# A change to a kernel

A Trainium2 kernel in raw Bass. Each change is traced through the code before it is run; then its result is given, and at the end why.

## The inputs

The reference program's inputs, by name, type and shape:

~~~text
x: float32 [8, 128, 512]
ctx_4096: float32 [8, 128, 512]
mask_1x1xSxS2_bk0: bool [1, 1, 128, 128]
mask_Bx1x4096_ff1: float32 [8, 1, 512]
g_xattn: float32 [2]
g_ffn: float32 [2]
L0_xattn_Wq: float32 [512, 4096]
L0_xattn_Wk: float32 [512, 1024]
L0_xattn_Wv: float32 [512, 1024]
L0_xattn_Wo: float32 [4096, 512]
L0_ffn_W_base: float32 [512, 512]
L0_ffn_b_base: float32 [512]
L0_ffn_lora_A: float32 [16, 8, 512]
L0_ffn_lora_B: float32 [16, 512, 8]
L0_ffn_router_W: float32 [16, 512]
L0_ffn_router_b: float32 [16]
L0_ffn_domain_prior: float32 [16]
L0_ffn_active: int32 [4]
L1_xattn_Wq: float32 [64, 128]
L1_xattn_bq: float32 [64]
L1_xattn_Wk: float32 [64, 128]
L1_xattn_bk: float32 [64]
L1_xattn_Wv: float32 [64, 128]
L1_xattn_bv: float32 [64]
L1_xattn_Wo: float32 [128, 64]
L1_xattn_bo: float32 [128]
L1_ffn_W_gate: float32 [512, 8]
L1_ffn_b_gate: float32 [8]
L1_ffn_W_e: float32 [8, 512, 512]
L1_ffn_b_e: float32 [8, 512]
~~~

## The kernel

This version passes the check below. Parts that the changes do not touch are left out, as marked.

~~~python
from contextlib import ExitStack
import concourse.bass as bass
from concourse import mybir
F32 = mybir.dt.float32
F32R = mybir.dt.float32r
U8 = mybir.dt.uint8
I32 = mybir.dt.int32
ALU = mybir.AluOpType
ACT = mybir.ActivationFunctionType
AX = mybir.AxisListType
P = 128
B = 8
D = 512
KT = D // P
N = B * P
KV = 8
G = 4
# ... lines 18 to 22 left out
ET, RANK = 16, 8
H1, DH = 8, 8
E1 = H1 * DH
VA = DH + 1
PATCH = D // P
EX = 8
CREDIT = 4
INV_SQRT_DH = float(1.0 / DH**0.5)
def flamingo_gated_two_layers(nc, x, ctx, ctx_t, mask_tq, mask_b, g_xattn, g_ffn, wq0, wk0, wv0, wo0,
# ... lines 32 to 34 left out
    with ExitStack() as stack:
        def sem(name):
            return stack.enter_context(nc.semaphore(name))
# ... lines 38 to 56 left out
        X = sb("X", [P, B, D])
        at_xt = place[0]
        xt_hi = sb("xt_hi", [P, KT, N], F32R)
        xt_lo = sb("xt_lo", [P, KT, N], F32R)
        h = sb("h", [P, 2, D])
        ident = sb("ident", [P, P])
# ... lines 63 to 73 left out
        mean = sb("mean", [P, B])
        rstd = sb("rstd", [P, B])
# ... lines 76 to 78 left out
        iota = sb("iota", [P, ET])
# ... lines 80 to 90 left out
        wq1 = sb("wq1", [P, 2, P])
        wk1 = sb("wk1", [P, 2, P])
        wv1 = sb("wv1", [P, E1])
        wo1 = sb("wo1", [E1, P])
        bq1 = sb("bq1", [P, 2])
        bk1 = sb("bk1", [P, 2])
        bv1_b = sb("bv1_b", [P, E1])
        bo1_c = sb("bo1_c", [P, 1])
        aug = sb("aug", [P, 3])
        bq1a = sb("bq1a", [P, 2])
        bk1a = sb("bk1a", [P, 2])
        wo1g = sb("wo1g", [E1, P])
        bo1g = sb("bo1g", [P, 1])
        wg = sb("wg", [P, KT, EX])
        wg_hi = sb("wg_hi", [P, KT, EX], F32R)
        wg_lo = sb("wg_lo", [P, KT, EX], F32R)
        bg = sb("bg", [P, EX])
        lower = sb("lower", [P, EX, EX])
# ... lines 109 to 126 left out
        v_ones = sb("v_ones", [P, B, 2, P + 4])
        e_w = sb("e_w", [P, 2, G * P])
        attn = sb("attn", [P, 2, G * P])
# ... lines 130 to 157 left out
        assert place[0] <= at_2
# ... lines 159 to 164 left out
        assert place[0] <= at_2
# ... lines 166 to 178 left out
        o_n = sb("o_n", [P, 2, PATCH * E1])
        o_t = sb("o_t", [E1, B, D])
        t_c = sb("t_c", [P, 2, D])
        be_b = sb("be_b", [P, 2, D])
        gl = sb("gl", [P, B, EX])
        rank_a = sb("rank_a", [P, B, EX, EX])
        rank_b = sb("rank_b", [P, B, EX, EX])
        rank = sb("rank", [P, B, EX])
        sel = sb("sel", [P, B, EX])
        place[0] = at_xt
# ... lines 189 to 195 stand in the diff
        stat_ok, aggr_ok, eps_ok, rstd_ok = sem("stat_ok"), sem("aggr_ok"), sem("eps_ok"), sem("rstd_ok")
        h_ok, ht_mm, hth_ok, htl_ok = sem("h_ok"), sem("ht_mm"), sem("hth_ok"), sem("htl_ok")
        cth_ok, ctl_ok = sem("cth_ok"), sem("ctl_ok")
        wkh_ok, wkl_ok, wvh_ok, wvl_ok = sem("wkh_ok"), sem("wkl_ok"), sem("wvh_ok"), sem("wvl_ok")
        wqh_ok, wql_ok, wo_hi_ok, wo_lo_ok = sem("wqh_ok"), sem("wql_ok"), sem("wo_hi_ok"), sem("wo_lo_ok")
        kp_mm, vp_mm, qp_mm, rot_ok, rope_ok, v_ok = sem("kp_mm"), sem("vp_mm"), sem("qp_mm"), sem("rot_ok"), sem("rope_ok"), sem("v_ok")
        s_mm, th_ok, ex_ok, e_ok = sem("s_mm"), sem("th_ok"), sem("ex_ok"), sem("e_ok")
        pv_mm, rec_ok, at_ok, at_mm = sem("pv_mm"), sem("rec_ok"), sem("at_ok"), sem("at_mm")
        ah_ok, al_ok, wo_mm, x1_ok = sem("ah_ok"), sem("al_ok"), sem("wo_mm"), sem("x1_ok")
        wb_in, ar_in, lb_in = sem("wb_in"), sem("ar_in"), sem("lb_in")
        wbh_ok, wbl_ok, bbg_ok = sem("wbh_ok"), sem("wbl_ok"), sem("bbg_ok")
        z_mm, lg_ok, lgm_ok, lge_ok = sem("z_mm"), sem("lg_ok"), sem("lgm_ok"), sem("lge_ok")
        lgs_ok, lgi_ok, al2_ok, zw_ok = sem("lgs_ok"), sem("lgi_ok"), sem("al2_ok"), sem("zw_ok")
        zt_mm, zt_ok, yb_mm, y_mm, tb_ok, x2_ok = sem("zt_mm"), sem("zt_ok"), sem("yb_mm"), sem("y_mm"), sem("tb_ok"), sem("x2_ok")
        ctxs_in = [sem("ctxs_in0"), sem("ctxs_in1")]
        maskb_in, kz_ok, va_ok = sem("maskb_in"), sem("kz_ok"), sem("va_ok")
        hc_ok, mm_ok, mf_ok = sem("hc_ok"), sem("mm_ok"), sem("mf_ok")
        pq_mm, pq_ev, cv_ok, kb_ok = sem("pq_mm"), sem("pq_ev"), sem("cv_ok"), sem("kb_ok")
        s2_mm, mx_ok, sb_ok, p_ok = sem("s2_mm"), sem("mx_ok"), sem("sb_ok"), sem("p_ok")
        wo1_ok, ot_mm, ot_ev = sem("wo1_ok"), sem("ot_mm"), sem("ot_ev")
        pt_mm, pt_ok, pv2_mm, oi_ok, on_ok = sem("pt_mm"), sem("pt_ok"), sem("pv2_mm"), sem("oi_ok"), sem("on_ok")
        gelu_ok, c2_mm, tc_ok, x3_ok = sem("gelu_ok"), sem("c2_mm"), sem("tc_ok"), sem("x3_ok")
        we_in = [sem("we_in0"), sem("we_in1")]
# ... lines 219 to 225 stand in the diff
        def heads(t):
            return t.rearrange("p (a c) -> p a c", a=4)
        def bcast(t, n):
            return t.unsqueeze(1).to_broadcast([t.shape[0], n, t.shape[-1]])
        def start_counts(engine, semaphores):
            for s in semaphores:
                engine.sem_inc(s, CREDIT)
        block = stack.enter_context(nc.Block())
        @block.sync
        def _(sp):
            def load_wk(g):
                sp.dma_start(wk_raw[:, :, :], wk0.rearrange("(k p) (g n) -> g p k n", p=P, g=KV)[g]).then_inc(wk_in, 16)
            def load_wv(p):
                sp.dma_start(wv_raw[:, :, :], wv0.rearrange("(k p) (g n) -> g p k n", p=P, g=PAIRS)[p]).then_inc(wv_in, 16)
            def load_wq(g):
                sp.dma_start(wq_raw[:, :, :], wq0.rearrange("(k p) (g n) -> g p k n", p=P, g=KV)[g]).then_inc(wq_in, 16)
# ... lines 242 to 255 stand in the diff
                if g % 2 == 0:
                    sp.wait_ge(vp_mm, CREDIT + 2 * g)
                    load_wv(g // 2)
                sp.wait_ge(wo_lo_ok, CREDIT + G * g)
                load_wo(g)
                sp.wait_ge(qp_mm, CREDIT + 8 * g)
                load_wq(g)
            sp.wait_ge(qp_mm, CREDIT + 8 * KV)
            sp.dma_start(wb_raw[:, :, :], wbase_t.rearrange("(k p) n -> p k n", p=P)).then_inc(wb_in, 16)
            sp.dma_start(ar_raw[:, :, 0:P], lora_a_t.rearrange("(k p) n -> p k n", p=P)).then_inc(ar_in, 16)
            sp.dma_start(ar_raw[:, :, P:ZR], router_t.rearrange("(k p) n -> p k n", p=P)).then_inc(ar_in, 16)
            sp.dma_start(lb[:, :], lora_b).then_inc(lb_in, 16)
            sp.dma_start(bb[:, :], bbase.unsqueeze(0).to_broadcast([P, D])).then_inc(lb_in, 16)
            sp.wait_ge(x1_ok, CREDIT + B * KV)
            def load_ctx(b, j):
                sp.dma_start(ctx_s[:, j, :], ctx[b]).then_inc(ctxs_in[j], 16)
            load_ctx(0, 0)
            load_ctx(1, 1)
            for b in range(B):
                sp.dma_start(mask_bb[:, b, :], mask_b[b, 0:1, :].to_broadcast([P, D])).then_inc(maskb_in, 16)
            def load_expert(e, j):
                sp.dma_start(we_raw[:, j, :, :], we[e].rearrange("(k p) n -> p k n", p=P)).then_inc(we_in[j], 16)
                sp.dma_start(be_b[:, j, :], be[e].unsqueeze(0).to_broadcast([P, D])).then_inc(be_in[j], 16)
            sp.wait_ge(x2_ok, CREDIT + B)
            load_expert(0, 0)
            load_expert(1, 1)
            for b in range(2, B):
                sp.wait_ge(pq_mm, CREDIT + 5 * (b - 1))
                load_ctx(b, b % 2)
            for e in range(2, EX):
                sp.wait_ge(wel_ok, CREDIT + 4 * (e - 1))
                sp.wait_ge(td_ok, CREDIT + B * (e - 1))
                load_expert(e, e % 2)
            for b in range(B):
                sp.wait_ge(x4_ok, CREDIT + B * (EX - 1) + 1 + b)
                sp.dma_start(out[b], X[:, b, :]).then_inc(out_done, 16)
            sp.wait_ge(out_done, 16 * B)
        @block.gpsimd
        def _(gp):
            start_counts(gp, (ones_ok, eps_ok, rstd_ok, wkl_ok, wvl_ok, wql_ok, wo_lo_ok, rope_ok, wbl_ok, x2_ok, kz_ok,
                              va_ok, kb_ok, wel_ok))
            nc.gpsimd.memset(ln_eps[:, :], LN_EPS)
# ... lines 298 to 303 stand in the diff
                nc.gpsimd.tensor_copy(mean[:, bass.ds(b, 1)], mean_var[:, j, 0:1])
                gp.wait_ge(eps_ok, CREDIT + B * n + b + 1)
                nc.gpsimd.tensor_tensor(rstd[:, bass.ds(b, 1)], var_eps[:, j:j + 1], minus_half[:, 0:1], ALU.pow).then_inc(rstd_ok, 1)
            def lo_part(dst, raw, hi, done):
                nc.gpsimd.tensor_tensor(dst, raw, hi.bitcast(F32), ALU.subtract).then_inc(done, 1)
            def wk_split(g):
                gp.wait_ge(wkh_ok, CREDIT + g + 1)
                lo_part(wk_lo[:, :, :], wk_raw[:, :, :], wk_hi[:, :, :], wkl_ok)
            def wv_split(p):
                gp.wait_ge(wvh_ok, CREDIT + p + 1)
                lo_part(wv_lo[:, :, :], wv_raw[:, :, :], wv_hi[:, :, :], wvl_ok)
            def wq_split(g, k):
                gp.wait_ge(wqh_ok, CREDIT + KT * g + k + 1)
                lo_part(wq_lo[:, k, :], wq_raw[:, k, :], wq_hi[:, k, :], wql_ok)
            def wo_split(g, k):
                gp.wait_ge(wo_hi_ok, CREDIT + G * g + k + 1)
                lo_part(wo_lo[:, k, :], wo_raw[:, k, :], wo_hi[:, k, :], wo_lo_ok)
            def rope_sum(g, r):
                gp.wait_ge(rot_ok, CREDIT + 10 * g + r + 1)
                if r < 2:
                    dst = k_t[:, r * HALF:(r + 1) * HALF]
                else:
                    half, head = divmod(r - 2, G)
                    dst = q_t[:, head, half * HALF:(half + 1) * HALF]
                nc.gpsimd.tensor_tensor(dst, rot_a[:, r % 2, :], rot_b[:, r % 2, :], ALU.add).then_inc(rope_ok, 1)
            def group(g, p, odd, last=False):
# ... lines 330 to 333 left out
                if last:
                    for b in range(B):
                        row_scale(1, b, b % 2)
                        if b < KT:
                            gp.wait_ge(wbh_ok, CREDIT + b + 1)
                            lo_part(wb_lo[:, b, :], wb_raw[:, b, :], wb_hi[:, b, :], wbl_ok)
                        if b == KT:
                            gp.wait_ge(wbh_ok, CREDIT + KT + 1)
                            lo_part(ar_lo[:, :, :], ar_raw[:, :, :], ar_hi[:, :, :], wbl_ok)
                    return
                wk_split(g + 1)
                for k in range(KT):
                    wq_split(g + 1, k)
                if odd:
                    wv_split(p + 1)
# ... lines 349 to 361 stand in the diff
            group(KV - 2, PAIRS - 1, False)
            group(KV - 1, PAIRS - 1, True, last=True)
            nc.gpsimd.memset(k_blk[:, :, :, :, :, :], 0.0).then_inc(kz_ok, 1)
            gp.wait_ge(x1_ok, CREDIT + B * KV)
            nc.gpsimd.memset(v_aug[:, :, :, :, :], 1.0).then_inc(va_ok, 1)
            def mixed(b, j):
                gp.wait_ge(tb_ok, CREDIT + b + 1)
                nc.gpsimd.tensor_tensor(X[:, b, :], X[:, b, :], t_b[:, j, :], ALU.add).then_inc(x2_ok, 1)
            mixed(0, 0)
            with gp.Fori(0, (B - 2) // 2) as i:
                mixed(2 * i + 1, 1)
                row_scale(2, 2 * i, 0)
                mixed(2 * i + 2, 0)
                row_scale(2, 2 * i + 1, 1)
            mixed(B - 1, 1)
            row_scale(2, B - 2, 0)
            row_scale(2, B - 1, 1)
            def keys(b, j):
                gp.wait_ge(mf_ok, CREDIT + b + 1)
                for grp in range(2):
                    gp.wait_ge(pq_ev, CREDIT + 4 * b + grp + 1)
                    for hd in range(4):
                        part = slice(32 * hd, 32 * hd + 32)
                        last = nc.gpsimd.tensor_tensor(
                            k_blk[part, j, grp, :, hd, :], heads(k_raw[part, grp, :]), heads(m_full[part, j, :]), ALU.mult)
                    last.then_inc(kb_ok, 1)
            gp.wait_ge(kz_ok, CREDIT + 1)
            gp.wait_ge(rstd_ok, CREDIT + 3 * B)
            with gp.Fori(0, B // 2) as i:
                for j in range(2):
                    keys(2 * i + j, j)
            def expert_lo(e, j, k):
                gp.wait_ge(weh_ok, CREDIT + 4 * e + k + 1)
                lo_part(we_lo[j][:, k, :], we_raw[:, j, k, :], we_hi[j][:, k, :], wel_ok)
            def attended(b, j):
                gp.wait_ge(tc_ok, CREDIT + b + 1)
                nc.gpsimd.tensor_tensor(X[:, b, :], X[:, b, :], t_c[:, j, :], ALU.add).then_inc(x3_ok, 1)
# ... lines 399 to 401 left out
            with gp.Fori(0, (B - 2) // 2) as i:
                attended(2 * i + 1, 1)
                row_scale(3, 2 * i, 0)
                attended(2 * i + 2, 0)
                row_scale(3, 2 * i + 1, 1)
            attended(B - 1, 1)
            row_scale(3, B - 2, 0)
            row_scale(3, B - 1, 1)
            with gp.Fori(0, EX // 2 - 1) as i:
# ... lines 411 to 413 left out
                    expert_lo(2 * i + 2, 0, k)
            for k in range(KT):
                expert_lo(EX - 1, 1, k)
        @block.scalar
        def _(ac):
            small = [
# ... lines 420 to 433 stand in the diff
                ac.dma_start(dst, src).then_inc(consts_in, 16)
            start_counts(ac, (ot_ev, prep_a, gates_ok, hth_ok, cth_ok, wkh_ok, wvh_ok, wqh_ok, wo_hi_ok, v_ok, th_ok, ex_ok, ah_ok, wbh_ok,
                              lge_ok, zt_ok, pq_ev, p_ok, pt_ok, gelu_ok, weh_ok, r_ok))
            def hi_part(dst, raw, done):
                nc.scalar.activation(dst, raw, ACT.Copy).then_inc(done, 1)
            def wk_split(g):
                ac.wait_ge(wk_in, 16 * g + 16)
                hi_part(wk_hi[:, :, :], wk_raw[:, :, :], wkh_ok)
            def wv_split(p):
                ac.wait_ge(wv_in, 16 * p + 16)
                hi_part(wv_hi[:, :, :], wv_raw[:, :, :], wvh_ok)
            def wq_split(g, k):
                if k == 0:
                    ac.wait_ge(wq_in, 16 * g + 16)
                hi_part(wq_hi[:, k, :], wq_raw[:, k, :], wqh_ok)
            def wo_split(g, k):
                if k == 0:
# ... lines 451 to 480 stand in the diff
                if not odd and not first:
                    for t in range(4):
                        values(p, t)
                def weights(b):
                    bank = ps[:, 2 + b % 2, :]
                    ac.wait_ge(s_mm, CREDIT + B * g + b + 1)
                    nc.scalar.activation(bank, bank, ACT.Tanh, scale=LOGIT_SCALE / CAP).then_inc(th_ok, 1)
                    ac.wait_ge(th_ok, CREDIT + B * g + b + 1)
                    nc.scalar.activation(bank, bank, ACT.Exp, scale=CAP).then_inc(ex_ok, 1)
                weights(0)
                weights(1)
                for b in range(B):
# ... lines 493 to 496 left out
                    nc.scalar.activation(at_hi[:, b % 2, :], ps[:, 6, :], ACT.Copy).then_inc(ah_ok, 1)
# ... lines 498 to 505 left out
                    elif b == 0:
                        wk_split(g + 1)
                    elif b < 1 + KT:
                        wq_split(g + 1, b - 1)
                    elif b == 1 + KT and odd:
# ... lines 511 to 518 left out
            def row_hi(b, j):
                ac.wait_ge(ht_mm, CREDIT + B + b + 1)
                ac.wait_ge(yb_mm, CREDIT + b - 1)
                nc.scalar.activation(ht_hi[:, j, :], ps[:, j, :], ACT.Copy).then_inc(hth_ok, 1)
            def mix(b, j, more):
# ... lines 524 to 528 left out
                nc.scalar.activation(z_wt[:, j, :], ps[:, 6, 0:P], ACT.Copy).then_inc(zt_ok, 1)
            ac.wait_ge(ht_mm, CREDIT + B + 1)
            nc.scalar.activation(ht_hi[:, 0, :], ps[:, 0, :], ACT.Copy).then_inc(hth_ok, 1)
# ... lines 532 to 536 left out
            def proj_out(b, j, n):
                dst, bias = ((k_raw[:, 0, :], bk1a[:, 0:1]), (k_raw[:, 1, :], bk1a[:, 1:2]),
# ... lines 539 to 542 left out
                nc.scalar.activation(dst, ps[:, n % 2, :], ACT.Identity, bias=bias).then_inc(pq_ev, 1)
            def turned(b, u):
                ac.wait_ge(pt_mm, CREDIT + 8 * b + u + 1)
                ac.wait_ge(pv2_mm, CREDIT + 8 * b + u - 1)
                nc.scalar.activation(p_t[:, u % 2, :], ps[:, 4 + u % 2, :], ACT.Copy).then_inc(pt_ok, 1)
            def out_turned(b, j):
                ac.wait_ge(ot_mm, CREDIT + b + 1)
                nc.scalar.activation(o_t[:, b, :], ps[0:E1, 6 + j, :], ACT.Copy).then_inc(ot_ev, 1)
# ... lines 551 to 584 left out
            with ac.Fori(0, B // 2) as i:
                for j in range(2):
                    ac.wait_ge(ht_mm, CREDIT + 2 * B + 2 * i + j + 1)
                    nc.scalar.activation(xt_hi[:, :, bass.ds((2 * i + j) * P, P)], heads(ps[:, j, :]), ACT.Copy).then_inc(hth_ok, 1)
            def expert(e, j, more):
                for b in range(B):
# ... lines 591 to 596 left out
                    nc.scalar.activation(r_d[:, b % 2, :], t_d[:, b % 2, :], ACT.Relu, scale=sel[:, b, bass.ds(e, 1)]).then_inc(r_ok, 1)
            with ac.Fori(0, EX // 2 - 1) as i:
                for j in range(2):
                    expert(2 * i + j, j, True)
            expert(EX - 2, 0, True)
            expert(EX - 1, 1, False)
        @block.vector
        def _(ve):
            start_counts(ve, (wo1_ok, ctl_ok, prep_v, cap_ok, stat_ok, aggr_ok, h_ok, htl_ok, rot_ok, e_ok, rec_ok, at_ok, al_ok,
                              x1_ok, bbg_ok, lg_ok, lgm_ok, lgs_ok, lgi_ok, al2_ok, zw_ok, tb_ok, hc_ok, mm_ok, mf_ok,
                              cv_ok, mx_ok, sb_ok, oi_ok, on_ok, tc_ok, x3_ok, sel_ok, rank_ok, td_ok, x4_ok))
            def row_stats(n, b, j, ready, before=0):
                ve.wait_ge(ready, 16 if n == 0 else CREDIT + before + b + 1)
                nc.vector.bn_stats(stats[:, j, :], X[:, b, :]).then_inc(stat_ok, 1)
# ... lines 611 to 640 stand in the diff
                if r < 2:
                    ve.wait_ge(kp_mm, CREDIT + 2 * g + r + 1)
                else:
                    ve.wait_ge(qp_mm, CREDIT + 8 * g + r - 1)
                ve.wait_ge(rope_ok, CREDIT + 10 * g + r - 1)
                nc.vector.tensor_tensor(heads(rot_a[:, r % 2, :]), heads(bank), bcast(cos[:, :], 4), ALU.mult)
                nc.vector.tensor_tensor(heads(rot_b[0:64, r % 2, :]), heads(bank[64:128, :]), bcast(sin[64:128, :], 4), ALU.mult)
                nc.vector.tensor_tensor(heads(rot_b[64:128, r % 2, :]), heads(bank[0:64, :]), bcast(sin[0:64, :], 4),
                                        ALU.mult).then_inc(rot_ok, 1)
            def turned(n, b, bank):
# ... lines 651 to 666 stand in the diff
            nc.vector.tensor_scalar(absent2[:, :], absent[:, :], -BIG, None, ALU.add).then_inc(prep_v, 1)
            ve.wait_ge(prep_v, CREDIT + step + 3)
            nc.vector.tensor_tensor(route_bias[:, :], route_1[:, :], absent2[:, :], ALU.add).then_inc(prep_v, 1)
            ve.wait_ge(prep_mm, CREDIT + 1)
# ... lines 671 to 676 stand in the diff
                    ve.wait_ge(ex_ok, CREDIT + B * g + b + 1)
                    ve.wait_ge(pv_mm, CREDIT + B * g + b - 1)
                    nc.vector.tensor_tensor(heads(e_w[:, b % 2, :]), heads(ps[:, 2 + b % 2, :]), bcast(cap[:, :], G),
                                            ALU.min).then_inc(e_ok, 1)
                def scale(b):
                    o = ps[:, 4:6, 0:2 * (P + 1)].rearrange("p a (c n) -> p a c n", c=2)
                    inv = denom_inv[:, b % 2, :].rearrange("p (a c) -> p a c", a=2)
# ... lines 684 to 687 left out
                    nc.vector.tensor_tensor(attn[:, b % 2, :].rearrange("p (a c n) -> p a c n", a=2, c=2), o[:, :, :, 0:P],
                                            inv.unsqueeze(3).to_broadcast([P, 2, 2, P]), ALU.mult).then_inc(at_ok, 1)
                def lo_of(b):
                    ve.wait_ge(ah_ok, CREDIT + B * g + b + 1)
                    ve.wait_ge(wo_mm, CREDIT + B * g + b - 1)
                    nc.vector.tensor_tensor(at_lo[:, b % 2, :], ps[:, 6, :], at_hi[:, b % 2, :].bitcast(F32),
                                            ALU.subtract).then_inc(al_ok, 1)
                def add(b):
                    ve.wait_ge(wo_mm, CREDIT + B * g + b + 1)
                    nc.vector.tensor_tensor(X[:, b, :], ps[:, 7, :], X[:, b, :], ALU.add).then_inc(x1_ok, 1)
                    if last and b >= 1:
                        row_stats(1, b - 1, (b - 1) % 2, x1_ok, B * LAST)
# ... lines 700 to 727 left out
            def mix_lo(b, j):
                ve.wait_ge(hth_ok, CREDIT + B + b + 1)
                nc.vector.tensor_tensor(ht_lo[:, j, :], ps[:, j, :], ht_hi[:, j, :].bitcast(F32), ALU.subtract).then_inc(htl_ok, 1)
            def mixed(b, j):
                ve.wait_ge(y_mm, CREDIT + b + 1)
                ve.wait_ge(x2_ok, CREDIT + b - 1)
                nc.vector.scalar_tensor_tensor(t_b[:, j, :], ps[:, 4 + j, :], tanh_g[:, 2:3], bbg[:, :], ALU.mult, ALU.add).then_inc(tb_ok, 1)
            def mix(b, j, first=False, last=False):
                ve.wait_ge(z_mm, CREDIT + b + 1)
                nc.vector.tensor_tensor(lg[:, j, :], ps[:, 2 + j, P:ZR], route_bias[:, :], ALU.add).then_inc(lg_ok, 1)
                ve.wait_ge(lg_ok, CREDIT + b + 1)
                nc.vector.tensor_reduce(lg_max[:, j:j + 1], lg[:, j, :], AX.X, ALU.max, negate=True).then_inc(lgm_ok, 1)
# ... lines 740 to 742 left out
                nc.vector.tensor_tensor_reduce(out=lg_n[:, j, :], in0=lg_e[:, j, :], in1=count[:, 4, :], scale=1.0, scalar=0.0,
                                               op0=ALU.mult, op1=ALU.add, accum_out=lg_sum[:, j:j + 1]).then_inc(lgs_ok, 1)
# ... lines 745 to 749 left out
                nc.vector.tensor_tensor(z_w[:, j, :].rearrange("p (e r) -> p e r", e=ET),
                                        ps[:, 2 + j, 0:P].rearrange("p (e r) -> p e r", e=ET),
                                        alpha[:, j, :].unsqueeze(2).to_broadcast([P, ET, RANK]), ALU.mult).then_inc(zw_ok, 1)
# ... lines 753 to 756 left out
            def first_rows(b, j):
                ve.wait_ge(rstd_ok, CREDIT + B + b + 1)
# ... lines 759 to 767 left out
            def rows(b, j):
                ve.wait_ge(rstd_ok, CREDIT + B * 2 + b + 1)
                normalise(b, j, hc_ok)
                nc.vector.tensor_scalar(m_mul[:, j, :], mask_bb[:, b, :], 0.0, aug[:, 0:1], ALU.is_gt, ALU.mult).then_inc(mm_ok, 1)
            def factors(b, j):
                ve.wait_ge(mm_ok, CREDIT + b + 1)
                nc.vector.tensor_scalar(m_full[:, j, :], m_mul[:, j, :], aug[:, 1:2], None, ALU.add).then_inc(mf_ok, 1)
            def values(b, j):
                ve.wait_ge(pq_mm, CREDIT + 5 * b + 5)
                nc.vector.tensor_tensor(v_aug[:, j, :, :, 0:DH],
                                        ps[:, 0, 0:PATCH * E1].rearrange("p (a h d) -> p a h d", a=PATCH, h=H1),
                                        bv1_b[:, :].rearrange("p (h d) -> p h d", h=H1).unsqueeze(1).to_broadcast([P, PATCH, H1, DH]),
                                        ALU.add).then_inc(cv_ok, 1)
            def row_max(b, u):
                ve.wait_ge(s2_mm, CREDIT + 8 * b + u + 1)
                nc.vector.tensor_reduce(s_max[:, u % 2, :], heads(ps[:, 2 + u % 2, :]), AX.X, ALU.max).then_inc(mx_ok, 1)
            def less_max(b, u):
                ve.wait_ge(mx_ok, CREDIT + 8 * b + u + 1)
                ve.wait_ge(p_ok, CREDIT + 8 * b + u - 1)
                nc.vector.tensor_tensor(heads(s_sub[:, u % 2, :]), heads(ps[:, 2 + u % 2, :]),
                                        s_max[:, u % 2, :].unsqueeze(2).to_broadcast([P, 4, P]), ALU.subtract).then_inc(sb_ok, 1)
            def over_sums(b, j):
# ... lines 790 to 793 left out
                nc.vector.tensor_tensor(o_n[:, j, :].rearrange("p (a d) -> p a d", d=DH), o[:, :, 0:DH],
                                        o_inv[:, j, :].unsqueeze(2).to_broadcast([P, PATCH * H1, DH]), ALU.mult).then_inc(on_ok, 1)
# ... lines 796 to 815 left out
            nc.vector.tensor_scalar(wo1g[:, :], wo1[:, :], tanh_g[0:E1, 1:2], None, ALU.mult).then_inc(wo1_ok, 1)
            nc.vector.tensor_scalar(bo1g[:, :], bo1_c[:, :], tanh_g[:, 1:2], None, ALU.mult).then_inc(wo1_ok, 1)
# ... lines 818 to 824 left out
            def output(b, j):
                ve.wait_ge(c2_mm, CREDIT + b + 1)
                ve.wait_ge(x3_ok, CREDIT + b - 1)
                nc.vector.scalar_tensor_tensor(t_c[:, j, :], ps[:, 2 + j, :], bo1g[:, 0:1], mask_bb[:, b, :],
                                               ALU.add, ALU.mult).then_inc(tc_ok, 1)
            def final_rows(b, j):
                ve.wait_ge(rstd_ok, CREDIT + B * 3 + b + 1)
# ... lines 832 to 847 left out
            nc.vector.tensor_tensor(gl[:, :, :], ps[:, 3, 0:B * EX].rearrange("p (b e) -> p b e", b=B), bcast(bg[:, :], B), ALU.add).then_inc(rank_ok, 1)
# ... lines 849 to 854 left out
            nc.vector.tensor_tensor(rank_b[:, :, :, :], rank_b[:, :, :, :], lower[:, :, :].unsqueeze(1).to_broadcast([P, B, EX, EX]), ALU.mult).then_inc(rank_ok, 1)
            ve.wait_ge(rank_ok, CREDIT + 4)
            nc.vector.tensor_tensor(rank_a[:, :, :, :], rank_a[:, :, :, :], rank_b[:, :, :, :], ALU.add).then_inc(rank_ok, 1)
            ve.wait_ge(rank_ok, CREDIT + 5)
            nc.vector.tensor_reduce(rank[:, :, :], rank_a[:, :, :, :], AX.X, ALU.add).then_inc(rank_ok, 1)
            ve.wait_ge(rank_ok, CREDIT + 6)
            nc.vector.tensor_scalar(sel[:, :, :], rank[:, :, :], 1.5, 0.5, ALU.is_lt, ALU.mult).then_inc(sel_ok, 1)
            def expert(e, j):
                ve.wait_ge(be_in[j], 8 * (e - j) + 16)
                def update(b):
                    ve.wait_ge(r_ok, CREDIT + B * e + b + 1)
                    nc.vector.scalar_tensor_tensor(X[:, b, :], r_d[:, b % 2, :], tanh_g[:, 3:4], X[:, b, :],
                                                   ALU.mult, ALU.add).then_inc(x4_ok, 1)
                for b in range(B):
                    ve.wait_ge(y2_mm, CREDIT + B * e + b + 1)
                    ve.wait_ge(r_ok, CREDIT + B * e + b - 1)
                    nc.vector.tensor_tensor(t_d[:, b % 2, :], ps[:, 4 + b % 4, :], be_b[:, j, :], ALU.add).then_inc(td_ok, 1)
# ... lines 872 to 874 left out
            with ve.Fori(0, EX // 2) as i:
# ... lines 876 to 878 left out
        def _(pe):
            start_counts(pe, (ot_mm, prep_mm, ht_mm, kp_mm, vp_mm, qp_mm, yb_mm, s_mm, pv_mm, at_mm, wo_mm, z_mm, zt_mm, y_mm, pq_mm, s2_mm,
                              pt_mm, pv2_mm, c2_mm, gate_mm, y2_mm))
            def product(dst, pairs, start=True, stop=True):
                n = len(pairs)
                for k, (w_hi, w_lo, x_hi, x_lo) in enumerate(pairs):
                    nc.tensor.matmul(dst, w_hi, x_hi, start=start and k == 0, stop=False)
# ... lines 886 to 896 stand in the diff
                    pe.wait_ge(wkl_ok, CREDIT + g + 1)
# ... lines 898 to 927 stand in the diff
                    half, head = divmod(q, G)
                    cols, rows = slice(half * HALF, (half + 1) * HALF), slice(head * P, (head + 1) * P)
                    if q == 0:
                        pe.wait_ge(wql_ok, CREDIT + KT * (g + 1))
                    if first and head == 0:
# ... lines 933 to 939 stand in the diff
                    product(ps[:, q % 2, :], [(wq_hi[:, k, rows], wq_lo[:, k, rows], xt_hi[:, k, cols], xt_lo[:, k, cols])
                                              for k in range(KT)]).then_inc(qp_mm, 1)
                def next_keys(half):
                    if not last:
                        pe.wait_ge(rot_ok, CREDIT + 10 * g + 9 + half)
                        key_tile(g + 1, half)
# ... lines 946 to 951 left out
                def weighted(b):
                    pe.wait_ge(e_ok, CREDIT + B * g + b + 1)
                    pe.wait_ge(at_ok, CREDIT + B * g + b)
                    for n in range(G):
                        at = (n % 2) * (P + 1)
                        last = nc.tensor.matmul(ps[:, 4 + n // 2, at:at + P + 1], e_w[:, b % 2, n * P:(n + 1) * P],
                                                v_ones[:, b, 1 if odd else 0, 0:P + 1], start=True, stop=True)
                    last.then_inc(pv_mm, 1)
                def turn(b):
                    pe.wait_ge(at_ok, CREDIT + B * g + b + 1)
                    pe.wait_ge(al_ok, CREDIT + B * g + b)
                    for n in range(G):
                        last = nc.tensor.transpose(ps[:, 6, n * P:(n + 1) * P], attn[:, b % 2, n * P:(n + 1) * P], ident[:, :])
                    last.then_inc(at_mm, 1)
                def output(b):
                    if b == 0:
                        pe.wait_ge(wo_lo_ok, CREDIT + G * (g + 1))
                    pe.wait_ge(al_ok, CREDIT + B * g + b + 1)
                    pe.wait_ge(x1_ok, CREDIT + B * g + b)
                    product(ps[:, 7, :], [(at_hi[:, b % 2, n * P:(n + 1) * P], at_lo[:, b % 2, n * P:(n + 1) * P],
                                           wo_hi[:, n, :], wo_lo[:, n, :]) for n in range(G)]).then_inc(wo_mm, 1)
                if not odd and not first:
                    for t in range(4):
# ... lines 975 to 980 stand in the diff
                weighted(0)
                scores(2)
                query_tile(7)
                turn(0)
                for b in range(1, B):
                    weighted(b)
# ... lines 987 to 994 left out
            group(0, 0, False, first=True)
# ... lines 996 to 1003 left out
            def lora(b, j):
                pe.wait_ge(zw_ok, CREDIT + b + 1)
                pe.wait_ge(zt_ok, CREDIT + b)
                nc.tensor.transpose(ps[:, 6, 0:P], z_w[:, j, :], ident[:, :]).then_inc(zt_mm, 1)
# ... lines 1008 to 1010 left out
            def mix(b, j, first=False, last=False):
# ... lines 1012 to 1015 left out
                rows = [(ht_hi[:, j, k * P:(k + 1) * P], ht_lo[:, j, k * P:(k + 1) * P]) for k in range(KT)]
                product(ps[:, 2 + j, 0:ZR], [(*rows[k], ar_hi[:, k, :], ar_lo[:, k, :]) for k in range(KT)]).then_inc(z_mm, 1)
# ... lines 1018 to 1020 left out
                product(ps[:, 4 + j, :], [(*rows[k], wb_hi[:, k, :], wb_lo[:, k, :]) for k in range(KT)], stop=False).then_inc(yb_mm, 1)
# ... lines 1022 to 1119 left out
            def expert(e, j, b):
                pe.wait_ge(td_ok, CREDIT + B * e + b - 3)
                product(ps[:, 4 + b % 4, :], [(*row_tiles(b)[k], we_hi[j][:, k, :], we_lo[j][:, k, :]) for k in range(KT)]).then_inc(y2_mm, 1)
# ... lines 1123 to 1145 left out
def _constants():
# ... lines 1147 to 1151 left out
    aug = np.zeros((P, 3), np.float32)
# ... lines 1153 to 1157 left out
    lower = np.broadcast_to(np.tril(np.ones((EX, EX), np.float32), -1), (P, EX, EX))
# ... lines 1159 to 1200 left out
~~~

## The check

Each version is built for the chip and then run in the instruction-level simulator with its race detector on. The run must end, and the outputs must be finite and agree with the reference within bounds. A version can fail by a data race, a semaphore race, a deadlock, NaN or inf, wrong values, a read of memory that it has not written, or a refusal by the build. The simulator fills memory that was never written with NaN and refuses most reads of bytes that still belong to an earlier tile. The race detector takes semaphore waits and drains, with what follows from them, as order. Queue order serves between TensorE's matmuls and transposes, except in the row-tile case below; on another engine it does not order a compute instruction's write after an earlier compute instruction's read, whatever the distance. It also counts as data races, when nothing orders them, two engines on one PSUM bank and 32-partition quadrant, reads included; two matmuls from different row tiles of one tiling mode into one bank and quadrant; and two Pool instructions in which different Q7 cores both read or both write the same 16 partitions, the cores being counted from each operand's start partition. A wait on an engine's compute instruction covers its earlier compute instructions. Most reads of SBUF or PSUM bytes last written under another tensor's name are refused, padding included.

## Change 1, to the kernel above

~~~diff
--- before.py
+++ after.py
@@ -189,7 +189,7 @@
         k_blk = sb("k_blk", [P, 2, 2, PATCH, 4, P])
         assert place[0] <= at_xt + 8 * KT * N
         ps = stack.enter_context(nc.psum_tensor("ps", [P, 8, 512], F32))
-        consts_in, x_in, ctxt_in = sem("consts_in"), [sem(f"x_in{k}") for k in range(4)], [sem(f"ctxt_in{k}") for k in range(2)]
+        consts_in, late_in, x_in, ctxt_in = sem("consts_in"), sem("late_in"), [sem(f"x_in{k}") for k in range(4)], [sem(f"ctxt_in{k}") for k in range(2)]
         wq_in, wk_in, wv_in, wo_in = sem("wq_in"), sem("wk_in"), sem("wv_in"), sem("wo_in")
         ones_ok, prep_v, prep_a, prep_mm = sem("ones_ok"), sem("prep_v"), sem("prep_a"), sem("prep_mm")
         cap_ok, gates_ok = sem("cap_ok"), sem("gates_ok")
@@ -219,7 +219,7 @@
         be_in = [sem("be_in0"), sem("be_in1")]
         weh_ok, wel_ok, gate_mm, sel_ok, rank_ok = sem("weh_ok"), sem("wel_ok"), sem("gate_mm"), sem("sel_ok"), sem("rank_ok")
         y2_mm, td_ok, r_ok, x4_ok, out_done = sem("y2_mm"), sem("td_ok"), sem("r_ok"), sem("x4_ok"), sem("out_done")
-        N_SMALL = 22
+        N_SMALL, N_LATE = 10, 12
         LAST = KV - 1
         PAIRS = KV // 2
         HALF = N // 2
@@ -242,14 +242,27 @@
             def load_wo(g):
                 sp.dma_start(wo_raw[:, :, :], wo0.rearrange("(g h p) n -> g p h n", p=P, h=G)[g]).then_inc(wo_in, 16)
             ctv = ctx_t.rearrange("(k p) n -> p k n", p=P)
+            def load_x(k):
+                sp.dma_start(X[:, 2 * k:2 * k + 2, :], x[2 * k:2 * k + 2].rearrange("b t d -> t b d")).then_inc(x_in[k], 16)
+            load_x(0)
+            load_wk(0)
             sp.dma_start(q_t[:, :, 0:HALF], ctv[:, :, 0:HALF]).then_inc(ctxt_in[0], 16)
-            load_wk(0)
+            load_wv(0)
             sp.dma_start(q_t[:, :, HALF:N], ctv[:, :, HALF:N]).then_inc(ctxt_in[1], 16)
-            load_wv(0)
-            for k in range(4):
-                sp.dma_start(X[:, 2 * k:2 * k + 2, :], x[2 * k:2 * k + 2].rearrange("b t d -> t b d")).then_inc(x_in[k], 16)
+            for k in range(1, 4):
+                load_x(k)
             load_wq(0)
             load_wo(0)
+            late = [
+                (aug[:, :], c_aug), (lower[:, :, :], c_lower),
+                (wq1[:, :, :], wq1p), (wk1[:, :, :], wk1p), (bq1[:, :], bq1p), (bk1[:, :], bk1p),
+                (wv1[:, :], wv1t), (wo1[:, :], wo1t), (bv1_b[:, :], bv1.unsqueeze(0).to_broadcast([P, E1])),
+                (bo1_c[:, :], bo1.unsqueeze(1)), (wg[:, :, :], wgate.rearrange("(k p) e -> p k e", p=P)),
+                (bg[:, :], bgate.unsqueeze(0).to_broadcast([P, EX])),
+            ]
+            assert len(late) == N_LATE
+            for dst, src in late:
+                sp.dma_start(dst, src).then_inc(late_in, 16)
             for g in range(1, KV):
                 sp.wait_ge(kp_mm, CREDIT + 2 * g)
                 load_wk(g)
@@ -298,6 +311,7 @@
             nc.gpsimd.memset(minus_half[:, :], -0.5).then_inc(ones_ok, 1)
             nc.gpsimd.memset(ones[:, :], 1.0).then_inc(ones_ok, 1)
             nc.gpsimd.memset(v_ones[:, :, :, :], 1.0).then_inc(ones_ok, 1)
+            gp.wait_ge(ones_ok, CREDIT + 3)
             def row_scale(n, b, j):
                 gp.wait_ge(aggr_ok, CREDIT + B * n + b + 1)
                 nc.gpsimd.tensor_tensor(var_eps[:, j:j + 1], mean_var[:, j, 1:2], ln_eps[:, :], ALU.add).then_inc(eps_ok, 1)
@@ -349,13 +363,15 @@
                 rope_sum(g + 1, 0)
                 rope_sum(g + 1, 1)
             wk_split(0)
+            row_scale(0, 0, 0)
+            row_scale(0, 1, 1)
+            wv_split(0)
+            for b in range(2, B):
+                row_scale(0, b, b % 2)
             rope_sum(0, 0)
-            wv_split(0)
+            for k in range(KT):
+                wq_split(0, k)
             rope_sum(0, 1)
-            for b in range(B):
-                row_scale(0, b, b % 2)
-                if b >= KT:
-                    wq_split(0, b - KT)
             with gp.Fori(0, PAIRS - 1) as p:
                 group(2 * p, p, False)
                 group(2 * p + 1, p, True)
@@ -420,14 +436,10 @@
                 (ident[:, :], c_ident), (cos[:, :], c_cos), (sin[:, :], c_sin), (mask8[:, :], mask_tq),
                 (gates[:, 0:2], g_xattn.unsqueeze(0).to_broadcast([P, 2])),
                 (gates[:, 2:4], g_ffn.unsqueeze(0).to_broadcast([P, 2])),
-                (iota[:, :], c_iota), (aug[:, :], c_aug), (lower[:, :, :], c_lower),
+                (iota[:, :], c_iota),
                 (active_i[:, :], active.unsqueeze(0).to_broadcast([P, 4])),
                 (prior_b[:, :], prior.unsqueeze(0).to_broadcast([P, ET])),
                 (rb[:, :], router_b.unsqueeze(0).to_broadcast([P, ET])),
-                (wq1[:, :, :], wq1p), (wk1[:, :, :], wk1p), (bq1[:, :], bq1p), (bk1[:, :], bk1p),
-                (wv1[:, :], wv1t), (wo1[:, :], wo1t), (bv1_b[:, :], bv1.unsqueeze(0).to_broadcast([P, E1])),
-                (bo1_c[:, :], bo1.unsqueeze(1)), (wg[:, :, :], wgate.rearrange("(k p) e -> p k e", p=P)),
-                (bg[:, :], bgate.unsqueeze(0).to_broadcast([P, EX])),
             ]
             assert len(small) == N_SMALL
             for dst, src in small:
@@ -451,30 +463,39 @@
                     ac.wait_ge(wo_in, 16 * g + 16)
                     ac.wait_ge(wo_mm, CREDIT + B * g)
                 hi_part(wo_hi[:, k, :], wo_raw[:, k, :], wo_hi_ok)
-            def values(p, t):
+            def values(p, t, bank=0):
                 ac.wait_ge(vp_mm, CREDIT + 4 * p + t + 1)
-                nc.scalar.activation(v_ones[:, 2 * t:2 * t + 2, :, 0:P], ps[:, t % 2, :].rearrange("p (b s n) -> p b s n", b=2, s=2),
+                nc.scalar.activation(v_ones[:, 2 * t:2 * t + 2, :, 0:P], ps[:, bank + t % 2, :].rearrange("p (b s n) -> p b s n", b=2, s=2),
                                      ACT.Copy, scale=tanh_g[:, 0:1]).then_inc(v_ok, 1)
-            for half in range(2):
+            def ctx_split(half):
                 ac.wait_ge(ctxt_in[half], 16)
                 cols = slice(half * HALF, (half + 1) * HALF)
                 for k in range(KT):
                     hi_part(ct_hi[:, k, cols], q_t[:, k, cols], cth_ok)
-                if half == 0:
-                    wk_split(0)
+            def row_hi_first(b):
+                ac.wait_ge(ht_mm, CREDIT + b + 1)
+                nc.scalar.activation(xt_hi[:, :, b * P:(b + 1) * P], heads(ps[:, 4 + b % 2, :]), ACT.Copy).then_inc(hth_ok, 1)
+            wk_split(0)
+            ctx_split(0)
             wv_split(0)
             ac.wait_ge(prep_v, CREDIT + 1)
             nc.scalar.activation(log_prior[:, :], prior_e[:, :], ACT.Ln).then_inc(prep_a, 1)
             nc.scalar.activation(tanh_g[:, :], gates[:, :], ACT.Tanh).then_inc(gates_ok, 1)
+            ctx_split(1)
             ac.wait_ge(gates_ok, CREDIT + 1)
             ac.wait_ge(ones_ok, CREDIT + 3)
-            for t in range(4):
-                values(0, t)
-            for b in range(B):
-                ac.wait_ge(ht_mm, CREDIT + b + 1)
-                nc.scalar.activation(xt_hi[:, :, b * P:(b + 1) * P], heads(ps[:, 4 + b % 2, :]), ACT.Copy).then_inc(hth_ok, 1)
-                if b >= 3 and b < 3 + KT:
-                    wq_split(0, b - 3)
+            values(0, 0, 2)
+            values(0, 1, 2)
+            for b in range(KT):
+                row_hi_first(b)
+            for k in range(KT):
+                wq_split(0, k)
+            values(0, 2, 2)
+            row_hi_first(4)
+            row_hi_first(5)
+            values(0, 3, 2)
+            row_hi_first(6)
+            row_hi_first(7)
             def group(g, p, odd, last=False, first=False):
                 for k in range(G):
                     wo_split(g, k)
@@ -611,30 +632,36 @@
                 ve.wait_ge(stat_ok, CREDIT + B * n + b + 1)
                 ve.wait_ge(rstd_ok, CREDIT + B * n + b - 1)
                 nc.vector.bn_aggr(mean_var[:, j, :], stats[:, j, :]).then_inc(aggr_ok, 1)
-            def normalise(b, j, done):
-                nc.vector.tensor_scalar(h[:, j, :], X[:, b, :], mean[:, bass.ds(b, 1)], rstd[:, bass.ds(b, 1)],
+            def normalise(b, j, done, rows=h):
+                nc.vector.tensor_scalar(rows[:, j, :], X[:, b, :], mean[:, bass.ds(b, 1)], rstd[:, bass.ds(b, 1)],
                                         ALU.subtract, ALU.mult).then_inc(done, 1)
-            for half in range(2):
+            def ctx_lo(half):
                 cols = slice(half * HALF, (half + 1) * HALF)
                 for k in range(KT):
                     ve.wait_ge(cth_ok, CREDIT + KT * half + k + 1)
                     nc.vector.tensor_tensor(ct_lo[:, k, cols], q_t[:, k, cols], ct_hi[:, k, cols].bitcast(F32), ALU.subtract).then_inc(ctl_ok, 1)
+            def first_rows_of(b):
+                ve.wait_ge(rstd_ok, CREDIT + b + 1)
+                if b >= 4:
+                    ve.wait_ge(ht_mm, CREDIT + b - 3)
+                normalise(b, b % 2, h_ok, h if b % 4 < 2 else attn)
+            row_stats(0, 0, 0, x_in[0])
+            row_stats(0, 1, 1, x_in[0])
+            ctx_lo(0)
+            first_rows_of(0)
+            first_rows_of(1)
             ve.wait_ge(consts_in, 16 * N_SMALL)
             nc.vector.tensor_scalar(prior_e[:, :], prior_b[:, :], 1e-12, None, ALU.add).then_inc(prep_v, 1)
             nc.vector.tensor_copy(active_f[:, :], active_i[:, :]).then_inc(prep_v, 1)
             nc.vector.tensor_copy(maskf[:, :], mask8[:, :]).then_inc(prep_v, 1)
-            nc.vector.tensor_copy(wg_hi[:, :, :], wg[:, :, :]).then_inc(prep_v, 1)
             nc.vector.memset(count[:, 0, :], 0.0).then_inc(prep_v, 1)
-            nc.vector.tensor_scalar(bq1a[:, :], bq1[:, :], aug[:, 2:3], None, ALU.add).then_inc(prep_v, 1)
-            nc.vector.tensor_scalar(bk1a[:, :], bk1[:, :], aug[:, 2:3], None, ALU.add).then_inc(prep_v, 1)
-            step = 7
+            step = 4
             ve.wait_ge(prep_v, CREDIT + step)
-            nc.vector.tensor_tensor(wg_lo[:, :, :], wg[:, :, :], wg_hi[:, :, :].bitcast(F32), ALU.subtract).then_inc(prep_v, 1)
             for k in range(4):
                 nc.vector.scalar_tensor_tensor(count[:, k + 1, :], iota[:, :], active_f[:, k:k + 1], count[:, k, :],
                                                ALU.is_equal, ALU.add).then_inc(prep_v, 1)
                 ve.wait_ge(prep_v, CREDIT + step + k + 2)
-            step += 5
+            step += 4
             nc.vector.tensor_scalar(absent[:, :], count[:, 4, :], 0.5, BIG, ALU.is_gt, ALU.mult).then_inc(prep_v, 1)
             def rotate(g, r):
                 bank = ps[:, r % 2, :]
@@ -651,16 +678,29 @@
                 ve.wait_ge(hth_ok, CREDIT + B * n + b + 1)
                 nc.vector.tensor_tensor(xt_lo[:, :, b * P:(b + 1) * P], heads(ps[:, bank, :]),
                                         xt_hi[:, :, b * P:(b + 1) * P].bitcast(F32), ALU.subtract).then_inc(htl_ok, 1)
+            def turned_first(b):
+                turned(0, b, 4 + b % 2)
+            ctx_lo(1)
+            row_stats(0, 2, 0, x_in[1])
+            row_stats(0, 3, 1, x_in[1])
+            turned_first(0)
+            first_rows_of(2)
+            turned_first(1)
+            first_rows_of(3)
+            row_stats(0, 4, 0, x_in[2])
+            row_stats(0, 5, 1, x_in[2])
+            turned_first(2)
+            first_rows_of(4)
+            turned_first(3)
+            first_rows_of(5)
             rotate(0, 0)
+            row_stats(0, 6, 0, x_in[3])
+            row_stats(0, 7, 1, x_in[3])
+            first_rows_of(6)
+            first_rows_of(7)
             rotate(0, 1)
-            for b in range(B + 3):
-                if b < B:
-                    row_stats(0, b, b % 2, x_in[b // 2])
-                if 2 <= b < B + 2:
-                    ve.wait_ge(rstd_ok, CREDIT + b - 1)
-                    normalise(b - 2, b % 2, h_ok)
-                if b >= 3:
-                    turned(0, b - 3, 4 + (b - 3) % 2)
+            for b in range(4, B):
+                turned_first(b)
             ve.wait_ge(prep_a, CREDIT + 1)
             nc.vector.tensor_tensor(route_1[:, :], log_prior[:, :], rb[:, :], ALU.add).then_inc(prep_v, 1)
             ve.wait_ge(prep_v, CREDIT + step + 2)
@@ -671,6 +711,13 @@
             nc.vector.tensor_scalar(cap[:, :], ps[:, 7, 0:P], 0.5, TINY, ALU.is_lt, ALU.mult).then_inc(prep_v, 1)
             ve.wait_ge(prep_v, CREDIT + step + 5)
             nc.vector.scalar_tensor_tensor(cap[:, :], maskf[:, :], BIG, cap[:, :], ALU.mult, ALU.add).then_inc(cap_ok, 1)
+            ve.wait_ge(late_in, 16 * N_LATE)
+            nc.vector.tensor_copy(wg_hi[:, :, :], wg[:, :, :]).then_inc(prep_v, 1)
+            nc.vector.tensor_scalar(bq1a[:, :], bq1[:, :], aug[:, 2:3], None, ALU.add).then_inc(prep_v, 1)
+            nc.vector.tensor_scalar(bk1a[:, :], bk1[:, :], aug[:, 2:3], None, ALU.add).then_inc(prep_v, 1)
+            ve.wait_ge(prep_v, CREDIT + step + 8)
+            nc.vector.tensor_tensor(wg_lo[:, :, :], wg[:, :, :], wg_hi[:, :, :].bitcast(F32), ALU.subtract).then_inc(prep_v, 1)
+            ve.wait_ge(prep_v, CREDIT + step + 9)
             ve.wait_ge(cap_ok, CREDIT + 1)
             def group(g, last=False):
                 def mask(b):
@@ -886,11 +933,11 @@
                     nc.tensor.matmul(dst, w_hi, x_lo, start=False, stop=False)
                     last = nc.tensor.matmul(dst, w_lo, x_hi, start=False, stop=stop and k == n - 1)
                 return last
-            def turn_rows(n, b, j, bank):
+            def turn_rows(n, b, j, bank, rows=h):
                 pe.wait_ge(h_ok, CREDIT + B * n + b + 1)
                 pe.wait_ge(htl_ok, CREDIT + B * n + b - 1)
                 for k in range(KT):
-                    last = nc.tensor.transpose(ps[:, bank, k * P:(k + 1) * P], h[:, j, k * P:(k + 1) * P], ident[:, :])
+                    last = nc.tensor.transpose(ps[:, bank, k * P:(k + 1) * P], rows[:, j, k * P:(k + 1) * P], ident[:, :])
                 last.then_inc(ht_mm, 1)
             def key_tile(g, half):
                 if half == 0:
@@ -898,30 +945,41 @@
                 cols = slice(half * HALF, (half + 1) * HALF)
                 product(ps[:, half, :], [(wk_hi[:, k, :], wk_lo[:, k, :], ct_hi[:, k, cols], ct_lo[:, k, cols])
                                          for k in range(KT)]).then_inc(kp_mm, 1)
-            def value_tile(p, t):
+            def value_tile(p, t, bank=0):
                 if t == 0:
                     pe.wait_ge(wvl_ok, CREDIT + p + 1)
-                if t < 2:
+                if t >= 2:
+                    pe.wait_ge(v_ok, CREDIT + 4 * p + t - 1)
+                elif bank == 0:
                     pe.wait_ge(rot_ok, CREDIT + 20 * p + t + 1)
-                else:
-                    pe.wait_ge(v_ok, CREDIT + 4 * p + t - 1)
                 for c in range(2):
                     rows = slice((2 * t + c) * P, (2 * t + c + 1) * P)
-                    last = product(ps[:, t % 2, c * 2 * P:(c + 1) * 2 * P],
+                    last = product(ps[:, bank + t % 2, c * 2 * P:(c + 1) * 2 * P],
                                    [(ct_hi[:, k, rows], ct_lo[:, k, rows], wv_hi[:, k, :], wv_lo[:, k, :]) for k in range(KT)])
                 last.then_inc(vp_mm, 1)
-            for half in range(2):
-                pe.wait_ge(ctl_ok, CREDIT + KT * (half + 1))
-                key_tile(0, half)
+            def turn_first(b):
+                turn_rows(0, b, b % 2, 4 + b % 2, h if b % 4 < 2 else attn)
+            pe.wait_ge(ctl_ok, CREDIT + KT)
+            key_tile(0, 0)
+            value_tile(0, 0, 2)
+            value_tile(0, 1, 2)
+            pe.wait_ge(consts_in, 16 * N_SMALL)
+            turn_first(0)
+            turn_first(1)
             pe.wait_ge(ones_ok, CREDIT + 2)
             pe.wait_ge(prep_v, CREDIT + 3)
-            pe.wait_ge(consts_in, 16 * N_SMALL)
             nc.tensor.matmul(ps[:, 7, 0:P], ones[:, :], maskf[:, :], start=True, stop=True).then_inc(prep_mm, 1)
-            for t in range(4):
-                value_tile(0, t)
-            for b in range(B):
-                turn_rows(0, b, b % 2, 4 + b % 2)
-            pe.wait_ge(cap_ok, CREDIT + 1)
+            pe.wait_ge(ctl_ok, CREDIT + 2 * KT)
+            key_tile(0, 1)
+            turn_first(2)
+            turn_first(3)
+            value_tile(0, 2, 2)
+            turn_first(4)
+            turn_first(5)
+            value_tile(0, 3, 2)
+            turn_first(6)
+            turn_first(7)
+            pe.wait_ge(late_in, 16 * N_LATE)
             pe.wait_ge(ones_ok, CREDIT + 3)
             def group(g, p, odd, last=False, first=False):
                 def query_tile(q):
@@ -933,7 +991,7 @@
                         pe.wait_ge(htl_ok, CREDIT + 4 * half + 4)
                     if q >= 2:
                         pe.wait_ge(rot_ok, CREDIT + 10 * g + q + 1)
-                    elif odd:
+                    elif odd or first:
                         pe.wait_ge(rot_ok, CREDIT + 10 * g + q + 1)
                     else:
                         pe.wait_ge(v_ok, CREDIT + 4 * p + q + 3)
@@ -975,6 +1033,9 @@
                         value_tile(p, t)
                 for q in range(6):
                     query_tile(q)
+                if first:
+                    pe.wait_ge(v_ok, CREDIT + 4)
+                    pe.wait_ge(cap_ok, CREDIT + 1)
                 scores(0)
                 scores(1)
                 query_tile(6)
~~~

### Trace

1. Hunks in order.
 - Semaphores: `late_in` is new. `N_SMALL` goes 22 to 10, with `N_LATE` 12.
 - sync: reordered loads of X, wk, wv and q_t; twelve late constants on `late_in`.
 - gpsimd: `gp.wait_ge(ones_ok, CREDIT + 3)` added; first-phase order of splits, `row_scale` and `rope_sum` changed.
 - scalar: `small` shortened; `values` gets a bank offset (banks 2 and 3); `ctx_split` and `row_hi_first` interleaved.
 - vector, first part: `normalise` takes `rows`; `ctx_lo`, `first_rows_of`; four `prep_v` producers removed from the front, `step = 4`, `step += 4`.
 - vector, second part: new interleaving of `row_stats`, `turned_first`, `rotate`; the late work on wg, bq1a, bk1a placed after `cap_ok`.
 - tensor: `turn_rows` takes `rows`; `value_tile` takes a bank; new start order, waits on `late_in` and `cap_ok`; `query_tile` waits on `rot_ok` if `first`.

2. Constants. The shortened `small` holds ident, cos, sin, mask8, two gates, iota, active_i, prior_b, rb: 10, equal to `N_SMALL`. `late` holds aug, lower, wq1, wk1, bq1, bk1, wv1, wo1, bv1_b, bo1_c, wg, bg: 12, equal to `N_LATE`. Waits are for 160 and 192, the full counts, which the Trainium skill (DMA: Bandwidth & Descriptors) requires before data counts as landed. Both asserts hold.

3. Is the start of the Pool queue satisfiable? `wk_split(0)` needs `wkh_ok` 5, given by scalar's first `wk_split(0)` after `wk_in` 16. `row_scale(0, 0, 0)` needs `aggr_ok` 5. Vector gives it from `row_stats(0, 0, 0, x_in[0])`, whose `rstd_ok` wait is for CREDIT - 1 = 3, under the credit. For b=1 the wait is CREDIT + 0. Pool then posts `rstd_ok` 5 and 6. `mean` is copied before the `rstd` instruction, so the wait on it covers the copy. The added `ones_ok` wait for 7 is met by the memsets of Pool itself. This part runs.

4. Vector, next. `ctx_lo(0)` waits `cth_ok` 5 to 8. Scalar issues `ctx_split(0)` after `wk_split(0)`, needing only `ctxt_in[0]`. `ctl_ok` reaches 8. `first_rows_of(0)` and `(1)` wait `rstd_ok` 5 and 6, met. Both write `h`; `h_ok` reaches 6. For b=2 and 3 the target would be `attn`, which `turn_first` reads with the same test `b % 4 < 2`; for b=4 the `ht_mm` wait CREDIT+1 covers the transposes of row 0. The two sides agree.

5. The `prep_v` count. Credit is 4, from `start_counts(ve, (wo1_ok, ctl_ok, prep_v, ...))`. Increments in issue order after the change: `prior_e` 5, `active_f` 6, `maskf` 7, memset of `count[:, 0, :]` 8. `step = 4`; the wait for CREDIT + 4 = 8 passes.
 Then the loop, k=0: `scalar_tensor_tensor(count[:, 1, :] ...)` gives 9. The following line is unchanged: `ve.wait_ge(prep_v, CREDIT + step + k + 2)` = 4 + 4 + 0 + 2 = 10.
 Can anything supply the tenth count?

6. In the earlier code the sequence was seven producers (11), then `wg_lo` (12), then k=0 (13), and the wait was 4 + 7 + 0 + 2 = 13. The +2 counted `wg_lo` and the count update. The `wg_lo` instruction now stands far below, after `cap_ok`, so it cannot run before this wait is passed.
 Middle trip k=1 would need 11 with only 10 issued; last trip k=3 would need 13 with 12 issued. The updated `step += 4` also treats the loop as ending at CREDIT + 8 = 12, one under that last wait.

7. Another engine as incrementer? Pool, scalar and tensor lists hold `ones_ok`, `prep_a`, `prep_mm`, not `prep_v`. Printed uses elsewhere are waits only: scalar for CREDIT+1, tensor for CREDIT+3. The later absolute waits fit vector-only counting: after `step` 8, `absent` is 9 above no credit, `route_1` is 10 = `step + 2`, `absent2` 11 = `step + 3`, `route_bias` 12, `cap` 13 = `step + 5`. The late three make 16 = `step + 8` and `wg_lo` 17 = `step + 9`. Every increment is thus accounted for by vector lines, and no spare one exists at k=0.

8. Consequence on the other queues. Vector stands at `prep_v` 9 against 10. Tensor passes `ctl_ok` 8, runs `key_tile(0, 0)`, two value tiles, `turn_first(0)` and `(1)`, and the `maskf` matmul at `prep_v` 7, then waits `ctl_ok` 12, which only `ctx_lo(1)` behind the blocked wait gives. Scalar passes `values(0, 0, 2)` and `(0, 1, 2)`, `row_hi_first(0)` and `(1)`, then needs `ht_mm` 7, which tensor has not reached. Pool finishes `wv_split(0)` and stops at `aggr_ok` 7 for b=2. Nobody can move.

9. Could a race show earlier than the stall? Work before it: value tiles go to banks 2 and 3, and scalar reads them after `vp_mm` 5 and 6. Row transposes go to banks 4 and 5, read by scalar after `ht_mm`. `key_tile(0, 0)` writes bank 0 and no `rotate` has run. The `maskf` product uses bank 7, which vector has not yet read. Pool's `var_eps[:, 0:1]` for row 2 is not reached. No two engines share a bank unordered in this stretch. The `v_ones` writes wait `ones_ok` 7, which closes against the memset. Ident is read after `consts_in` 160 on tensor itself.

10. Could the address of `attn` clash with live bytes? The placement lines are left out, and the first write to it in this phase, row 2, lies behind the blocked wait, so it cannot come first.

11. Weighing: the `late_in`, bank and row-buffer changes hold together for the stretch that executes. The unmet `prep_v` threshold at k=0 is certain on every schedule, since its missing increment sits later in the same queue. The forecast is a deadlock with vector waiting for 10 at 9 and the three other compute engines waiting behind it.

Verdict before the run: it deadlocks (chance of passing: 3 in 100).

### Result

The version deadlocked.

~~~text
DeadlockException: Deadlock detected!
simulate(): machine quiescent with 62 timeline(s) still parked — deadlock:
  core 0 I-1010: parked on SemWait { wait: SyncWait { sync_type: semaphore, id: 123, ant_name: Some("ht_mm"), wait_mode: sem_ge_imm, wait_value: Some(7), wait_reg: None }, receive_overhead_ns: 8 }
  core 0 I-199: parked on SemWait { wait: SyncWait { sync_type: semaphore, id: 136, ant_name: Some("kp_mm"), wait_mode: sem_ge_imm, wait_value: Some(6), wait_reg: None }, receive_overhead_ns: 0 }
  core 0 I-2334: parked on SemWait { wait: SyncWait { sync_type: semaphore, id: 113, ant_name: Some("prep_v"), wait_mode: sem_ge_imm, wait_value: Some(10), wait_reg: None }, receive_overhead_ns: 7 }
[cut]
~~~

## Trying a fix

Steps 5 to 7 found it: `prep_v` 10 is the k=0 wait with 9 given. Step 8 covers scalar's `ht_mm` 7; `kp_mm` 6 is sync waiting before `load_wk(1)`. The rest is cut. The wait must drop the moved `wg_lo` count.

~~~diff
--- before.py
+++ after.py
@@ -661,5 +661,5 @@
                 nc.vector.scalar_tensor_tensor(count[:, k + 1, :], iota[:, :], active_f[:, k:k + 1], count[:, k, :],
                                                ALU.is_equal, ALU.add).then_inc(prep_v, 1)
-                ve.wait_ge(prep_v, CREDIT + step + k + 2)
+                ve.wait_ge(prep_v, CREDIT + step + k + 1)
             step += 4
             nc.vector.tensor_scalar(absent[:, :], count[:, 4, :], 0.5, BIG, ALU.is_gt, ALU.mult).then_inc(prep_v, 1)
~~~

The four loop waits become 9 to 12, each the count of the update just issued, and the last equals CREDIT + 8, where `step += 4` ends. The later waits up to `step + 9` already fit. The newly reached stretch, with rows 2 to 7 in `attn`, banks 2 and 3 for values and the `late_in` wait, traces without a cycle or an open bank. The left-out placement of `attn` is the main remaining risk. Chance of passing: 88 in 100.

The patched version passed the check.

The pass confirms the count: the loop waits now ask for 9 to 12, each posted just before. The patch cures the fault, adds no order beyond what each update and the line for `absent` need from the update before, and gives up no part of the change. It also let the later stretch run, with the writes to `attn`, whose placement the forecast left open over left-out lines. The forecast's "rows 2 to 7 in `attn`" is wrong: by the test `b % 4 < 2`, only rows 2, 3, 6 and 7 go to `attn`, and rows 4 and 5 go to `h`. The patched version was not run on a chip.

## Why change 1 failed

The rule is the code's own arithmetic: a `wait_ge` needs its count from increments that can come before it, and here only earlier lines of the vector queue can give them.

In the passing kernel `step` was 7, and `wg_lo`, issued between the wait for `step` and the loop, supplied the count that the literal `+ 2` included.

A chip would hang too, since the next increment stands behind the wait in the same queue; the Trainium skill (Debugging Trainium Hangs) names unsatisfiable semaphore waits as a cause. Not run on a chip.

The trace in hindsight. The forecast was right, and by the real cause. Steps 5, 6 and 7 decided it and hold. The message confirms step 8's scalar wait and adds sync's wait on `kp_mm`, which the trace did not list. Step 10 left the placement of `attn`, whose lines are left out, open behind the blocked wait; the patched version runs those writes under the check, which settles it for the simulator only. The trace named no second fault, and the run of the patched version showed none.

To carry over. When increments of a counting semaphore are moved past waits that use absolute thresholds, in a loop or not, recount each threshold from the credit up, including literal offsets such as `+ k + 2` that silently counted a moved instruction, not just the `step` variable that was updated.
